# A change to a kernel

A Trainium2 kernel in Tile for eight cores. Each change is traced through the code before it is run; then its result is given, and at the end why.

## The inputs

From the reference program:

~~~python
kernel_name = 'mk_decoder_postln_d1_seqx_r4_f30bfd'
~~~

The reference program's inputs, by name, type and shape, before any split over the cores:

~~~text
x: bfloat16 [4, 512, 256]
ctx_1024: bfloat16 [4, 64, 256]
L0_attn_w_q: bfloat16 [256, 256]
L0_attn_w_k: bfloat16 [256, 256]
L0_attn_w_v: bfloat16 [256, 256]
L0_attn_w_o: bfloat16 [256, 256]
L0_xattn_wq: bfloat16 [256, 256]
L0_xattn_bq: bfloat16 [256]
L0_xattn_wk: bfloat16 [256, 256]
L0_xattn_bk: bfloat16 [256]
L0_xattn_wv: bfloat16 [256, 256]
L0_xattn_bv: bfloat16 [256]
L0_xattn_wo: bfloat16 [256, 256]
L0_xattn_bo: bfloat16 [256]
L0_ffn_router_w: bfloat16 [8, 256]
L0_ffn_w1: bfloat16 [8, 1024, 256]
L0_ffn_w2: bfloat16 [8, 256, 1024]
~~~

## The kernel

This version passes the check below.

~~~python
import concourse.bass as bass
import concourse.tile as tile
from concourse import mybir
from concourse.masks import make_identity
BF = mybir.dt.bfloat16
F32 = mybir.dt.float32
I32 = mybir.dt.int32
ALU = mybir.AluOpType
ACT = mybir.ActivationFunctionType
AX = mybir.AxisListType
ET = mybir.EngineType
EIGHT = ("core_a", "core_b", "hbm")
FOUR = ("core_a", "core_b")
def input_shard_spec():
    return {
        "x": (FOUR, None, None),
        "ctx_1024": (FOUR, None, None),
        "L0_ffn_w1": (EIGHT, None, None),
        "L0_ffn_w2": (EIGHT, None, None),
    }
def kernel(tc, ins, outs):
    nc = tc.nc
    out = outs[0]
    x, ctx = ins["x"], ins["ctx_1024"]
    pid = nc.sync.partition_id()
    half = pid % 2
    V, A, G, PE = nc.vector, nc.scalar, nc.gpsimd, nc.tensor
    with tc.tile_pool(name="w", bufs=1) as W, tc.tile_pool(name="s", bufs=2) as S, tc.tile_pool(name="e", bufs=6) as E, \
            tc.tile_pool(name="h", bufs=4) as H, tc.tile_pool(name="p", bufs=1, space=bass.MemoryType.PSUM) as P:
        def psS():
            return P.tile([128, 1024], F32, name="ps_s", tag="s", bufs=2)
        def psM(dt=F32):
            return P.tile([128, 512 if dt == F32 else 1024], dt, name="ps_m", tag="m", bufs=3)
        def psO():
            return P.tile([128, 512], F32, name="ps_o", tag="o", bufs=1)
        xin = W.tile([128, 4, 256], BF, name="xin")
        sw = W.tile([128, 4, 2, 256], BF, name="sw")
        xw = W.tile([128, 4, 2, 256], BF, name="xw")
        w1n = W.tile([128, 8, 256], BF, name="w1n")
        w2n = W.tile([128, 2, 1024], BF, name="w2n")
        ctxn = W.tile([64, 256], BF, name="ctxn")
        rwn = W.tile([8, 256], BF, name="rwn")
        bqk = W.tile([128, 2, 2], BF, name="bqk")
        bv = W.tile([1, 256], BF, name="bv")
        bob = W.tile([128, 256], BF, name="bob")
        for i, n in ((1, "k"), (0, "q"), (2, "v"), (3, "o")):
            A.dma_start(out=sw[:, i], in_=ins["L0_attn_w_" + n].rearrange("(c p) d -> p c d", p=128))
        nc.sync.dma_start(out=xin[:, 0:2, :], in_=x[0, bass.ds(half * 256, 256), :].rearrange("(c p) d -> p c d", p=128))
        nc.sync.dma_start(out=xin[:, 2:4, :], in_=x[0, bass.ds((1 - half) * 256, 256), :].rearrange("(c p) d -> p c d", p=128))
        nc.sync.dma_start(out=w1n[:], in_=ins["L0_ffn_w1"][0].rearrange("(c p) d -> p c d", p=128))
        nc.sync.dma_start(out=w2n[:], in_=ins["L0_ffn_w2"][0].rearrange("(c p) d -> p c d", p=128))
        nc.sync.dma_start(out=ctxn[:], in_=ctx[0])
        for i, n in ((1, "k"), (2, "v"), (0, "q"), (3, "o")):
            nc.sync.dma_start(out=xw[:, i], in_=ins["L0_xattn_w" + n].rearrange("(c p) d -> p c d", p=128))
        for i, n in enumerate(("q", "k")):
            nc.sync.dma_start(out=bqk[:, i], in_=ins["L0_xattn_b" + n].rearrange("(c p) -> p c", p=128))
        nc.sync.dma_start(out=bv[:], in_=ins["L0_xattn_bv"].rearrange("(o d) -> o d", o=1))
        nc.sync.dma_start(out=bob[:], in_=ins["L0_xattn_bo"].rearrange("(o d) -> o d", o=1).to_broadcast([128, 256]))
        nc.sync.dma_start(out=rwn[:], in_=ins["L0_ffn_router_w"][:, :])
        pi = W.tile([128, 1], I32, name="pi")
        G.iota(pi[:], pattern=[[0, 1]], base=0, channel_multiplier=1)
        ident = W.tile([128, 128], BF, name="ident")
        make_identity(nc, ident[:])
        cg = W.tile([128, 8, 16], F32, name="cg")
        G.iota(cg[:], pattern=[[1, 8], [0, 16]], base=0, channel_multiplier=0, allow_small_or_imprecise_dtypes=True)
        pg = W.tile([128, 1], I32, name="pg")
        V.tensor_scalar(pg[:], pi[:], 4, None, op0=ALU.logical_shift_right)
        pgx = W.tile([128, 1], I32, name="pgx")
        V.tensor_scalar(pgx[:], pg[:], 1, None, op0=ALU.bitwise_xor)
        pb = W.tile([128, 1], I32, name="pb")
        V.tensor_scalar(pb[:], pg[:], 1, None, op0=ALU.bitwise_and)
        pgf = W.tile([128, 2], F32, name="pgf")
        V.tensor_copy(pgf[:, 0:1], pg[:])
        V.tensor_copy(pgf[:, 1:2], pgx[:])
        msk = W.tile([128, 2], F32, name="msk")
        V.tensor_copy(msk[:, 1:2], pb[:])
        V.tensor_scalar(msk[:, 0:1], pb[:], -1.0, 1.0, op0=ALU.mult, op1=ALU.add)
        omsk = W.tile([128, 2], F32, name="omsk")
        V.tensor_scalar(omsk[:], msk[:], -0.0625, 0.0625, op0=ALU.mult, op1=ALU.add)
        mhalf = W.tile([128, 2], F32, name="mhalf")
        V.tensor_scalar(mhalf[:], msk[:], -0.5, None, op0=ALU.mult)
        bswm = W.tile([128, 2, 128], BF, name="bswm")
        cgf = cg[:].rearrange("p a b -> p (a b)")
        for par in range(2):
            V.tensor_scalar(bswm[:, par, :], cgf, pgf[:, 1:2], mhalf[:, par:par + 1], op0=ALU.is_equal, op1=ALU.mult)
        rowm = W.tile([128, 8], BF, name="rowm")
        V.tensor_scalar(rowm[:], cg[:, :, 0], pgf[:, 0:1], None, op0=ALU.is_equal)
        nhalf = W.tile([128, 1], F32, name="nhalf")
        G.memset(nhalf[:], -0.5)
        va = W.tile([128, 4, 16, 17], BF, name="va")
        G.memset(va[:, :, :, 16:17], 1.0)
        ones = W.tile([128, 128], BF, name="ones")
        G.memset(ones[:], 1.0)
        v2b = W.tile([128, 8, 2, 17], BF, name="v2b")
        G.memset(v2b[:], 0.0)
        G.memset(v2b[0:64, :, 0, 16:17], 1.0)
        G.memset(v2b[64:128, :, 1, 16:17], 1.0)
        tri = W.tile([128, 128], F32, name="tri")
        G.iota(tri[:], pattern=[[1, 128]], base=0, channel_multiplier=-1, allow_small_or_imprecise_dtypes=True)
        ups = W.tile([128, 128], BF, name="ups")
        V.tensor_scalar(ups[:], tri[:], 0.0, None, op0=ALU.is_gt)
        iof = W.tile([128, 128], F32, name="iof")
        G.iota(iof[:], pattern=[[1, 128]], base=1, channel_multiplier=0, allow_small_or_imprecise_dtypes=True)
        io1 = W.tile([128, 128], BF, name="io1")
        V.tensor_copy(io1[:], iof[:])
        NY = 3
        yS = [W.tile([128, 4, 128], BF, name=f"yS{i}") for i in range(NY)]
        for i in range(NY):
            G.memset(yS[i][:], 0.0)
        xT = W.tile([128, 2, 512], BF, name="xT")
        swT = W.tile([128, 4, 2, 256], BF, name="swT")
        kT = W.tile([128, 2, 2, 512], BF, name="kT")
        qT = W.tile([128, 2, 2, 256], BF, name="qT")
        aq = W.tile([128, 2, 256], BF, name="aq")
        qs = W.tile([128, 2, 256], BF, name="qs")
        blk = W.tile([128, 2, 2, 128], BF, name="blk")
        rec = W.tile([128, 4, 16], F32, name="rec")
        ctxT = W.tile([128, 2, 64], BF, name="ctxT")
        rwT = W.tile([128, 2, 8], BF, name="rwT")
        k2T = W.tile([128, 2, 64], BF, name="k2T")
        k2b = W.tile([128, 2, 8, 64], BF, name="k2b")
        bqf = W.tile([128, 2, 2], F32, name="bqf")
        x2 = W.tile([128, 2, 256], BF, name="x2")
        Pm = W.tile([128, 2, 8, 128], BF, name="Pm")
        Pw = W.tile([128, 2, 8, 128], BF, name="Pw")
        GT = W.tile([128, 2, 8, 128], BF, name="GT")
        xg = W.tile([128, 8, 2, 2, 128], BF, name="xg")
        wown = W.tile([128, 4096], BF, name="wown")
        wall = W.tile([128, 8, 4096], BF, name="wall")
        res = W.tile([128, 2, 256], BF, name="res")
        rall = [W.tile([128, 8, 256], BF, name=f"rall{t}") for t in range(2)]
        def transposes(ps, srcs, w=128):
            for i, s in enumerate(srcs):
                p = s.shape[0]
                PE.transpose(ps[:s.shape[1], i * w:i * w + p], s, ident[:p, :p])
        def swtr(i, copy):
            ps = psM(BF)
            transposes(ps, [sw[:, i, t, c * 128:(c + 1) * 128] for c in range(2) for t in range(2)])
            copy(swT[:, i].rearrange("p c d -> p (c d)"), ps[:, 0:512])
        swtr(1, V.tensor_copy)
        ps = psM(BF)
        transposes(ps, [xin[:, t, c * 128:(c + 1) * 128] for c in range(2) for t in range(2)])
        A.copy(xT[:, :, 0:256], ps[:, 0:512].rearrange("p (c q) -> p c q", c=2))
        swtr(0, V.tensor_copy)
        ps = psM(BF)
        transposes(ps, [xin[:, 2 + t, c * 128:(c + 1) * 128] for c in range(2) for t in range(2)])
        A.copy(xT[:, :, 256:512], ps[:, 0:512].rearrange("p (c q) -> p c q", c=2))
        def qkprep(c):
            pk = psM()
            for k in range(2):
                PE.matmul(pk[:], swT[:, 1, k, c * 128:(c + 1) * 128], xT[:, k, :], start=k == 0, stop=k == 1)
            pq = psM()
            for k in range(2):
                PE.matmul(pq[:, 0:256], swT[:, 0, k, c * 128:(c + 1) * 128], xT[:, k, 0:256], start=k == 0, stop=k == 1)
            km = S.tile([128, 1], F32, name="km")
            V.tensor_reduce(km[:], pk[:], axis=AX.X, op=ALU.max, apply_absolute_value=True)
            A.activation(aq[:, c, :], pq[:, 0:256], ACT.Abs)
            A.copy(qs[:, c, :], pq[:, 0:256])
            V.tensor_scalar(blk[:, c].rearrange("p a b -> p (a b)"), bswm[:].rearrange("p a b -> p (a b)"), km[:], None, op0=ALU.mult)
            A.activation(kT[:, c, 0, :], pk[:], ACT.Identity, bias=omsk[:, 0:1], scale=msk[:, 0:1])
            pb = psM()
            for par in range(2):
                PE.matmul(pb[:, par * 256:par * 256 + 256], blk[:, c, par, :], aq[:, c, :], start=True, stop=True)
            for par in range(2):
                V.scalar_tensor_tensor(qT[:, c, par, :], qs[:, c, :], msk[:, par:par + 1], pb[:, par * 256:par * 256 + 256], op0=ALU.mult, op1=ALU.add)
                if par == 0:
                    if c == 0:
                        A.activation(kT[:, c, 1, :], pk[:], ACT.Identity, bias=omsk[:, 1:2], scale=msk[:, 1:2])
                    else:
                        V.tensor_scalar(kT[:, c, 1, :], pk[:], msk[:, 1:2], omsk[:, 1:2], op0=ALU.mult, op1=ALU.add)
        def scores(t, c):
            es = {}
            for par in range(2):
                for jj in range(2):
                    ps = psS()
                    for kt in range(4):
                        for j2 in range(2):
                            j = jj * 2 + j2
                            PE.matmul(ps[:, j2 * 512 + kt * 128:j2 * 512 + kt * 128 + 128], kT[32 * j:32 * j + 32, c, par, kt * 128:(kt + 1) * 128],
                                      qT[32 * j:32 * j + 32, c, par, t * 128:(t + 1) * 128], start=True, stop=True)
                    e = E.tile([128, 2, 4, 128], BF, name="e")
                    A.activation(e[:].rearrange("p a b c -> p (a b c)"), ps[:], ACT.Exp, scale=0.25)
                    es[par, jj] = e
            return es
        def norm(po, a, t, kind, h0, n):
            v = po.rearrange("p (h d) -> p h d", d=17)
            r = rec[:, kind * 2 + t, h0:h0 + n]
            V.reciprocal(r, v[:, :, 16])
            V.tensor_tensor(a.rearrange("p (h d) -> p h d", d=16), v[:, :, 0:16], r.unsqueeze(2).to_broadcast([128, n, 16]), op=ALU.mult)
        def av(t, c, es, a, aT):
            po = psO()
            for par in range(2):
                for jj in range(2):
                    for j2 in range(2):
                        h = 4 * jj + 2 * j2 + par
                        for kt in range(4):
                            PE.matmul(po[:, h * 17:h * 17 + 17], es[par, jj][:, j2, kt, :], va[:, kt, c * 8 + h, :], start=kt == 0, stop=kt == 3)
            norm(po[:, 0:136], a[:, c * 128:(c + 1) * 128], t, 0, c * 8, 8)
            pt = psM(BF)
            transposes(pt, [a[:, c * 128:(c + 1) * 128]])
            V.tensor_copy(aT[:, c, :], pt[:, 0:128])
        def ln(src, resid, dst):
            r = S.tile([128, 256], F32, name="ln_r")
            V.tensor_tensor(r[:], src, resid, op=ALU.add)
            st = S.tile([128, 6], F32, name="ln_st")
            V.bn_stats(st[:], r[:])
            mv = S.tile([128, 2], F32, name="ln_mv")
            V.bn_aggr(mv[:], st[:])
            rs = S.tile([128, 1], F32, name="ln_rs")
            G.tensor_scalar(rs[:], mv[:, 1:2], 1e-5, None, op0=ALU.add)
            G.tensor_tensor(rs[:], rs[:], nhalf[:], op=ALU.pow)
            V.tensor_scalar(dst, r[:], mv[:, 0:1], rs[:], op0=ALU.subtract, op1=ALU.mult)
        def chain(t, aT):
            ps = psM()
            for k in range(2):
                PE.matmul(ps[:, 0:256], aT[:, k, :], swT[:, 3, k, :], start=k == 0, stop=k == 1)
            x1 = S.tile([128, 256], BF, name="x1")
            ln(ps[:, 0:256], xin[:, t, :], x1[:])
            x1b = S.tile([128, 256], F32, name="x1b")
            G.tensor_tensor(x1b[:], x1[:], bob[:], op=ALU.add)
            pt = psM(BF)
            transposes(pt, [x1[:, 0:128], x1[:, 128:256]])
            x1T = S.tile([128, 2, 128], BF, name="x1T")
            V.tensor_copy(x1T[:].rearrange("p a b -> p (a b)"), pt[:, 0:256])
            pq = psM()
            for c in range(2):
                for k in range(2):
                    PE.matmul(pq[:, c * 128:c * 128 + 128], xw[:, 0, k, c * 128:(c + 1) * 128], x1T[:, k, :], start=k == 0, stop=k == 1)
            q2T = S.tile([128, 2, 128], BF, name="q2T")
            e2 = S.tile([128, 8, 128], BF, name="e2")
            for c in range(2):
                V.tensor_scalar(q2T[:, c, :], pq[:, c * 128:c * 128 + 128], bqf[:, 0, c:c + 1], None, op0=ALU.add)
                px = psM()
                for j in range(4):
                    PE.matmul(px[:, j * 128:j * 128 + 128], k2b[:, c, 2 * j:2 * j + 2, :].rearrange("p a b -> p (a b)"), q2T[:, c, :], start=True, stop=True)
                A.activation(e2[:, c * 4:c * 4 + 4, :].rearrange("p a b -> p (a b)"), px[:], ACT.Exp, scale=0.25)
            po = psM()
            for cj in range(8):
                PE.matmul(po[:, cj * 34:cj * 34 + 34], e2[:, cj, :], v2b[:, cj].rearrange("p a b -> p (a b)"), start=True, stop=True)
            a2 = S.tile([128, 256], BF, name="a2")
            norm(po[:, 0:272], a2[:], t, 1, 0, 16)
            pt = psM(BF)
            transposes(pt, [a2[:, 0:128], a2[:, 128:256]])
            a2T = S.tile([128, 2, 128], BF, name="a2T")
            V.tensor_copy(a2T[:].rearrange("p a b -> p (a b)"), pt[:, 0:256])
            ps = psM()
            for k in range(2):
                PE.matmul(ps[:, 0:256], a2T[:, k, :], xw[:, 3, k, :], start=k == 0, stop=k == 1)
            ln(ps[:, 0:256], x1b[:], x2[:, t, :])
            pt = psM(BF)
            transposes(pt, [x2[:, t, 0:128], x2[:, t, 128:256]])
            x2T = S.tile([128, 2, 128], BF, name="x2T")
            V.tensor_copy(x2T[:].rearrange("p a b -> p (a b)"), pt[:, 0:256])
            pr = psM()
            for k in range(2):
                PE.matmul(pr[:, 0:8], x2T[:, k, :], rwT[:, k, :], start=k == 0, stop=k == 1)
            lg = S.tile([128, 8], F32, name="lg")
            V.tensor_copy(lg[:], pr[:, 0:8])
            m8 = S.tile([128, 8], F32, name="m8")
            V.max(m8[:], lg[:])
            cnt = S.tile([128, 8], BF, name="cnt")
            V.tensor_scalar(cnt[:], lg[:], m8[:, 1:2], None, op0=ALU.is_ge)
            pc = psM()
            PE.matmul(pc[:, 0:8], ups[:], cnt[:], start=True, stop=True)
            PE.matmul(pc[:, 8:16], ones[:], cnt[:], start=True, stop=True)
            pos = S.tile([128, 8], F32, name="pos")
            V.scalar_tensor_tensor(pos[:], pc[:, 0:8], 1.0, cnt[:], op0=ALU.add, op1=ALU.mult)
            if t == 0:
                V.tensor_scalar(c0[:], pc[0:1, 8:16], 1.0, None, op0=ALU.max)
            else:
                V.tensor_tensor(nreg[:], pc[0:1, 8:16], c0[:], op=ALU.max)
            nm = S.tile([128, 1], F32, name="nm")
            V.tensor_scalar(nm[:], m8[:, 0:1], -1.0, None, op0=ALU.mult)
            pe = S.tile([128, 8], F32, name="pe")
            zs = S.tile([128, 1], F32, name="zs")
            A.activation(pe[:], lg[:], ACT.Exp, bias=nm[:], accum_out=zs[:])
            for q in range(2):
                for e in range(4 * q, 4 * q + 4):
                    V.tensor_scalar(Pm[:, t, e, :], io1[:], pos[:, e:e + 1], None, op0=ALU.is_equal)
                for k in range(2):
                    pd = psM()
                    PE.matmul(pd[:], x2[:, t, k * 128:(k + 1) * 128], Pm[:, t, 4 * q:4 * q + 4, :].rearrange("p a b -> p (a b)"), start=True, stop=True)
                    (V.tensor_copy if k == 0 or t == 0 else A.copy)(xg[:, 4 * q:4 * q + 4, k, t, :], pd[:].rearrange("p (e s) -> p e s", e=4))
            V.reciprocal(zs[:], zs[:])
            wr = S.tile([128, 8], F32, name="wr")
            V.tensor_scalar(wr[:], pe[:], zs[:], None, op0=ALU.mult)
            for e in range(8):
                V.tensor_scalar(Pw[:, t, e, :], io1[:], pos[:, e:e + 1], wr[:, e:e + 1], op0=ALU.is_equal, op1=ALU.mult)
            pt = psM(BF)
            transposes(pt, [Pw[:, t, e, :] for e in range(8)])
            V.tensor_copy(GT[:, t].rearrange("p a b -> p (a b)"), pt[:])
        c0 = W.tile([1, 8], F32, name="c0")
        nreg = W.tile([1, 8], I32, name="nreg")
        at = [S.tile([128, 256], BF, name="at") for _ in range(2)]
        aT = [S.tile([128, 2, 128], BF, name="aT") for _ in range(2)]
        qkprep(0)
        es = scores(0, 0)
        swtr(2, V.tensor_copy)
        for g in range(2):
            ps = psM()
            for i in range(2):
                kt = 2 * g + i
                for k in range(2):
                    PE.matmul(ps[:, i * 256:i * 256 + 256], xT[:, k, kt * 128:(kt + 1) * 128], swT[:, 2, k, :], start=k == 0, stop=k == 1)
            V.tensor_copy(va[:, 2 * g:2 * g + 2, :, 0:16], ps[:].rearrange("p (t h d) -> p t h d", t=2, d=16))
        qkprep(1)
        av(0, 0, es, at[0], aT[0])
        es = scores(0, 1)
        for j in range(2):
            ps = psM(BF)
            transposes(ps, [w1n[:, t, j * 128:(j + 1) * 128] for t in range(8)])
            V.tensor_copy(wown[:, j * 1024:(j + 1) * 1024], ps[:])
        for j in range(2):
            ps = psM(BF)
            transposes(ps, [w2n[:, c, h * 128:(h + 1) * 128] for h in range(j * 4, j * 4 + 4) for c in range(2)])
            V.tensor_copy(wown[:, 2048 + j * 1024:2048 + (j + 1) * 1024], ps[:])
        with tc.collective(replica_groups=[list(range(8))], shared_outs=[wall[:]], sems=1, stream="w") as cc:
            (recv,) = cc.sems
            inc = cc.remote_dma_broadcast_einops(wall[:], wown[:], remote_sem=recv, repeat="R p f -> S p R f")
            cc.wait_inc(recv, inc, acquire=[wall[:]])
        av(0, 1, es, at[0], aT[0])
        swtr(3, V.tensor_copy)
        ps = psM(BF)
        for c in range(2):
            PE.transpose(ps[:, c * 64:c * 64 + 64], ctxn[:, c * 128:(c + 1) * 128], ident[0:64, 0:64])
            PE.transpose(ps[:, 128 + c * 8:136 + c * 8], rwn[:, c * 128:(c + 1) * 128], ident[0:8, 0:8])
        V.tensor_copy(ctxT[:].rearrange("p a b -> p (a b)"), ps[:, 0:128])
        V.tensor_copy(rwT[:].rearrange("p a b -> p (a b)"), ps[:, 128:144])
        V.tensor_copy(bqf[:], bqk[:])
        ps = psM()
        for c in range(2):
            for k in range(2):
                PE.matmul(ps[:, c * 64:c * 64 + 64], xw[:, 1, k, c * 128:(c + 1) * 128], ctxT[:, k, :], start=k == 0, stop=k == 1)
            V.tensor_scalar(k2T[:, c, :], ps[:, c * 64:c * 64 + 64], bqf[:, 1, c:c + 1], None, op0=ALU.add)
            V.tensor_tensor(k2b[:, c], k2T[:, c, :].unsqueeze(1).to_broadcast([128, 8, 64]), rowm[:].unsqueeze(2).to_broadcast([128, 8, 64]), op=ALU.mult)
        ps = psM()
        for r in range(2):
            o = ps[r * 64:r * 64 + 64, 0:256]
            for k in range(2):
                PE.matmul(o, ctxT[:, k, :], xw[:, 2, k, :], start=k == 0, stop=False)
            PE.matmul(o, ones[0:1, 0:64], bv[:], start=False, stop=True)
            pv = o.rearrange("p (s r d) -> p s r d", s=8, r=2)
            V.tensor_copy(v2b[r * 64:r * 64 + 64, :, r, 0:16], pv[:, :, r, :])
        chain(0, aT[0])
        for c in range(2):
            es = scores(1, c)
            av(1, c, es, at[1], aT[1])
        chain(1, aT[1])
        SR = {}
        for et, eng, d in ((ET.PE, PE, 2), (ET.Activation, A, 8), (ET.DVE, V, 4)):
            _, ns = nc.values_load_multi_w_load_instructions(nreg[0:1, :], engines=[et], min_val=0, max_val=128, skip_runtime_bounds_check_because="a tile has 128 tokens")
            SR[et] = [eng.shape_register(e) for e in range(8)]
            for g in range(2):
                eng.move_shape(SR[et][g * 4:g * 4 + 4], [[(1, ns[g * 4 + i]), (128, d)] for i in range(4)])
        w1T = wall[:, :, 0:2048].rearrange("p e (k h) -> p e k h", k=2)
        w2T = wall[:, :, 2048:4096].rearrange("p e (h d) -> p e h d", h=8)
        acc = psO()
        for e in range(8):
            rp, ra, rv = SR[ET.PE][e], SR[ET.Activation][e], SR[ET.DVE][e]
            py = psM()
            pyv = py[:].rearrange("p (c t s) -> p c t s", c=2, t=2)
            hts = []
            for hq in range(2):
                ph = psS()
                phv = ph[:].rearrange("p (i t s) -> p i t s", i=4, t=2)
                for i in range(4):
                    hc = hq * 4 + i
                    for k in range(2):
                        PE.matmul(phv[:, i].shape_from_register(rp), w1T[:, e, k, hc * 128:hc * 128 + 128], xg[:, e, k].shape_from_register(rp), start=k == 0, stop=k == 1)
                hT = H.tile([128, 8, 128], BF, name="hT")
                A.activation(hT[:].shape_from_register(ra), ph[:].rearrange("p (a s) -> p a s", s=128).shape_from_register(ra), ACT.Gelu)
                hts.append(hT)
            for hq in range(2):
                for i in range(4):
                    hc = hq * 4 + i
                    for c in range(2):
                        PE.matmul(pyv[:, c].shape_from_register(rp), w2T[:, e, hc, c * 128:c * 128 + 128], hts[hq][:, 2 * i:2 * i + 2, :].shape_from_register(rp),
                                  start=(hc == 0 and c == 0), stop=hc == 7, skip_group_check=True)
            ys = yS[e % NY]
            V.tensor_copy(ys[:].shape_from_register(rv), py[:].rearrange("p (a s) -> p a s", s=128).shape_from_register(rv))
            pt = psM(BF)
            transposes(pt, [ys[:, c * 2 + t, :] for t in range(2) for c in range(2)])
            yv = S.tile([128, 2, 256], BF, name="yv")
            V.tensor_copy(yv[:].rearrange("p a b -> p (a b)"), pt[:, 0:512])
            for t in range(2):
                PE.matmul(acc[:, t * 256:t * 256 + 256], GT[:, t, e, :], yv[:, t, :], start=(e == 0 and t == 0), stop=e == 7, skip_group_check=True)
        of = out.rearrange("b s d -> (b s) d").rearrange("(r t p) d -> p r t d", r=8, t=2)
        for t in range(2):
            ln(acc[:, t * 256:t * 256 + 256], x2[:, t, :], res[:, t, :])
            with tc.collective(replica_groups=[list(range(8))], shared_outs=[rall[t][:]], sems=1, stream=f"r{t}") as cc:
                (recv,) = cc.sems
                inc = cc.remote_dma_broadcast_einops(rall[t][:], res[:, t, :], remote_sem=recv, repeat="R p f -> S p R f")
                cc.wait_inc(recv, inc, acquire=[rall[t][:]])
            nc.sync.dma_start(out=of[:, :, t, :], in_=rall[t][:])
~~~

## The check

Each version is built for the chip and then run in the instruction-level simulator with its race detector on. The run must end, and the outputs must be finite and agree with the reference within bounds. A version can fail by a data race, a semaphore race, a deadlock, NaN or inf, wrong values, a read of memory that it has not written, or a refusal by the build. The simulator fills memory that was never written with NaN and refuses most reads of bytes that still belong to an earlier tile. Tile gives a tile its slot at its first write; tiles of one tag take their slots in the order in which the code first writes them, while other ready work may be reordered; a deadlock over slots is found when the kernel is built.

## Change 1, to the kernel above

~~~diff
--- before.py
+++ after.py
@@ -22,18 +22,21 @@
     nc = tc.nc
     out = outs[0]
     x, ctx = ins["x"], ins["ctx_1024"]
-    pid = nc.sync.partition_id()
-    half = pid % 2
+    half = nc.sync.partition_id() % 2
+    qoff = (nc.tensor.partition_id() % 2) * 256
     V, A, G, PE = nc.vector, nc.scalar, nc.gpsimd, nc.tensor
     with tc.tile_pool(name="w", bufs=1) as W, tc.tile_pool(name="s", bufs=2) as S, tc.tile_pool(name="e", bufs=6) as E, \
             tc.tile_pool(name="h", bufs=4) as H, tc.tile_pool(name="p", bufs=1, space=bass.MemoryType.PSUM) as P:
         def psS():
             return P.tile([128, 1024], F32, name="ps_s", tag="s", bufs=2)
         def psM(dt=F32):
-            return P.tile([128, 512 if dt == F32 else 1024], dt, name="ps_m", tag="m", bufs=3)
-        def psO():
-            return P.tile([128, 512], F32, name="ps_o", tag="o", bufs=1)
+            return P.tile([128, 512 if dt == F32 else 1024], dt, name="ps_m", tag="m", bufs=2)
+        def psO(dt=F32):
+            return P.tile([128, 512 if dt == F32 else 1024], dt, name="ps_o", tag="o", bufs=2)
+        def psL(dt=F32):
+            return P.tile([128, 1024 if dt == F32 else 2048], dt, name="ps_l", tag="s", bufs=2)
         xin = W.tile([128, 4, 256], BF, name="xin")
+        xown = W.tile([128, 2, 256], BF, name="xown")
         sw = W.tile([128, 4, 2, 256], BF, name="sw")
         xw = W.tile([128, 4, 2, 256], BF, name="xw")
         w1n = W.tile([128, 8, 256], BF, name="w1n")
@@ -45,10 +48,11 @@
         bob = W.tile([128, 256], BF, name="bob")
         for i, n in ((1, "k"), (0, "q"), (2, "v"), (3, "o")):
             A.dma_start(out=sw[:, i], in_=ins["L0_attn_w_" + n].rearrange("(c p) d -> p c d", p=128))
-        nc.sync.dma_start(out=xin[:, 0:2, :], in_=x[0, bass.ds(half * 256, 256), :].rearrange("(c p) d -> p c d", p=128))
-        nc.sync.dma_start(out=xin[:, 2:4, :], in_=x[0, bass.ds((1 - half) * 256, 256), :].rearrange("(c p) d -> p c d", p=128))
+        for i in range(2):
+            nc.sync.dma_start(out=xin[:, 2 * i:2 * i + 2, :], in_=x[0, 256 * i:256 * i + 256, :].rearrange("(c p) d -> p c d", p=128))
         nc.sync.dma_start(out=w1n[:], in_=ins["L0_ffn_w1"][0].rearrange("(c p) d -> p c d", p=128))
         nc.sync.dma_start(out=w2n[:], in_=ins["L0_ffn_w2"][0].rearrange("(c p) d -> p c d", p=128))
+        nc.sync.dma_start(out=xown[:], in_=x[0, bass.ds(half * 256, 256), :].rearrange("(c p) d -> p c d", p=128))
         nc.sync.dma_start(out=ctxn[:], in_=ctx[0])
         for i, n in ((1, "k"), (2, "v"), (0, "q"), (3, "o")):
             nc.sync.dma_start(out=xw[:, i], in_=ins["L0_xattn_w" + n].rearrange("(c p) d -> p c d", p=128))
@@ -57,6 +61,7 @@
         nc.sync.dma_start(out=bv[:], in_=ins["L0_xattn_bv"].rearrange("(o d) -> o d", o=1))
         nc.sync.dma_start(out=bob[:], in_=ins["L0_xattn_bo"].rearrange("(o d) -> o d", o=1).to_broadcast([128, 256]))
         nc.sync.dma_start(out=rwn[:], in_=ins["L0_ffn_router_w"][:, :])
+        A.preload_act_table_set("natural_log_exp_and_others")
         pi = W.tile([128, 1], I32, name="pi")
         G.iota(pi[:], pattern=[[0, 1]], base=0, channel_multiplier=1)
         ident = W.tile([128, 128], BF, name="ident")
@@ -87,6 +92,11 @@
         V.tensor_scalar(rowm[:], cg[:, :, 0], pgf[:, 0:1], None, op0=ALU.is_equal)
         nhalf = W.tile([128, 1], F32, name="nhalf")
         G.memset(nhalf[:], -0.5)
+        epst = W.tile([128, 1], F32, name="epst")
+        G.memset(epst[:], 1e-5)
+        kc = W.tile([1, 5], I32, name="kc")
+        for i, v in enumerate((1, 128, 2, 8, 4)):
+            G.memset(kc[:, i:i + 1], v)
         va = W.tile([128, 4, 16, 17], BF, name="va")
         G.memset(va[:, :, :, 16:17], 1.0)
         ones = W.tile([128, 128], BF, name="ones")
@@ -149,9 +159,9 @@
             pk = psM()
             for k in range(2):
                 PE.matmul(pk[:], swT[:, 1, k, c * 128:(c + 1) * 128], xT[:, k, :], start=k == 0, stop=k == 1)
-            pq = psM()
-            for k in range(2):
-                PE.matmul(pq[:, 0:256], swT[:, 0, k, c * 128:(c + 1) * 128], xT[:, k, 0:256], start=k == 0, stop=k == 1)
+            pq = psO()
+            for k in range(2):
+                PE.matmul(pq[:, 0:256], swT[:, 0, k, c * 128:(c + 1) * 128], xT[:, k, bass.ds(qoff, 256)], start=k == 0, stop=k == 1)
             km = S.tile([128, 1], F32, name="km")
             V.tensor_reduce(km[:], pk[:], axis=AX.X, op=ALU.max, apply_absolute_value=True)
             A.activation(aq[:, c, :], pq[:, 0:256], ACT.Abs)
@@ -196,10 +206,10 @@
                         for kt in range(4):
                             PE.matmul(po[:, h * 17:h * 17 + 17], es[par, jj][:, j2, kt, :], va[:, kt, c * 8 + h, :], start=kt == 0, stop=kt == 3)
             norm(po[:, 0:136], a[:, c * 128:(c + 1) * 128], t, 0, c * 8, 8)
-            pt = psM(BF)
+            pt = psO(BF)
             transposes(pt, [a[:, c * 128:(c + 1) * 128]])
             V.tensor_copy(aT[:, c, :], pt[:, 0:128])
-        def ln(src, resid, dst):
+        def ln(src, resid, dst, on_act=False):
             r = S.tile([128, 256], F32, name="ln_r")
             V.tensor_tensor(r[:], src, resid, op=ALU.add)
             st = S.tile([128, 6], F32, name="ln_st")
@@ -207,22 +217,27 @@
             mv = S.tile([128, 2], F32, name="ln_mv")
             V.bn_aggr(mv[:], st[:])
             rs = S.tile([128, 1], F32, name="ln_rs")
-            G.tensor_scalar(rs[:], mv[:, 1:2], 1e-5, None, op0=ALU.add)
-            G.tensor_tensor(rs[:], rs[:], nhalf[:], op=ALU.pow)
+            if on_act:
+                A.activation(rs[:], mv[:, 1:2], ACT.Ln, bias=epst[:])
+                A.activation(rs[:], rs[:], ACT.Exp, scale=-0.5)
+            else:
+                G.tensor_scalar(rs[:], mv[:, 1:2], 1e-5, None, op0=ALU.add)
+                G.tensor_tensor(rs[:], rs[:], nhalf[:], op=ALU.pow)
             V.tensor_scalar(dst, r[:], mv[:, 0:1], rs[:], op0=ALU.subtract, op1=ALU.mult)
         def chain(t, aT):
-            ps = psM()
+            pool = psL if t else psM
+            ps = pool()
             for k in range(2):
                 PE.matmul(ps[:, 0:256], aT[:, k, :], swT[:, 3, k, :], start=k == 0, stop=k == 1)
             x1 = S.tile([128, 256], BF, name="x1")
-            ln(ps[:, 0:256], xin[:, t, :], x1[:])
+            ln(ps[:, 0:256], xown[:, t, :], x1[:], t == 1)
             x1b = S.tile([128, 256], F32, name="x1b")
             G.tensor_tensor(x1b[:], x1[:], bob[:], op=ALU.add)
-            pt = psM(BF)
+            pt = pool(BF)
             transposes(pt, [x1[:, 0:128], x1[:, 128:256]])
             x1T = S.tile([128, 2, 128], BF, name="x1T")
             V.tensor_copy(x1T[:].rearrange("p a b -> p (a b)"), pt[:, 0:256])
-            pq = psM()
+            pq = pool()
             for c in range(2):
                 for k in range(2):
                     PE.matmul(pq[:, c * 128:c * 128 + 128], xw[:, 0, k, c * 128:(c + 1) * 128], x1T[:, k, :], start=k == 0, stop=k == 1)
@@ -230,28 +245,28 @@
             e2 = S.tile([128, 8, 128], BF, name="e2")
             for c in range(2):
                 V.tensor_scalar(q2T[:, c, :], pq[:, c * 128:c * 128 + 128], bqf[:, 0, c:c + 1], None, op0=ALU.add)
-                px = psM()
+                px = pool()
                 for j in range(4):
                     PE.matmul(px[:, j * 128:j * 128 + 128], k2b[:, c, 2 * j:2 * j + 2, :].rearrange("p a b -> p (a b)"), q2T[:, c, :], start=True, stop=True)
-                A.activation(e2[:, c * 4:c * 4 + 4, :].rearrange("p a b -> p (a b)"), px[:], ACT.Exp, scale=0.25)
-            po = psM()
+                A.activation(e2[:, c * 4:c * 4 + 4, :].rearrange("p a b -> p (a b)"), px[:, 0:512], ACT.Exp, scale=0.25)
+            po = pool()
             for cj in range(8):
                 PE.matmul(po[:, cj * 34:cj * 34 + 34], e2[:, cj, :], v2b[:, cj].rearrange("p a b -> p (a b)"), start=True, stop=True)
             a2 = S.tile([128, 256], BF, name="a2")
             norm(po[:, 0:272], a2[:], t, 1, 0, 16)
-            pt = psM(BF)
+            pt = pool(BF)
             transposes(pt, [a2[:, 0:128], a2[:, 128:256]])
             a2T = S.tile([128, 2, 128], BF, name="a2T")
             V.tensor_copy(a2T[:].rearrange("p a b -> p (a b)"), pt[:, 0:256])
-            ps = psM()
+            ps = pool()
             for k in range(2):
                 PE.matmul(ps[:, 0:256], a2T[:, k, :], xw[:, 3, k, :], start=k == 0, stop=k == 1)
-            ln(ps[:, 0:256], x1b[:], x2[:, t, :])
-            pt = psM(BF)
+            ln(ps[:, 0:256], x1b[:], x2[:, t, :], t == 1)
+            pt = pool(BF)
             transposes(pt, [x2[:, t, 0:128], x2[:, t, 128:256]])
             x2T = S.tile([128, 2, 128], BF, name="x2T")
             V.tensor_copy(x2T[:].rearrange("p a b -> p (a b)"), pt[:, 0:256])
-            pr = psM()
+            pr = pool()
             for k in range(2):
                 PE.matmul(pr[:, 0:8], x2T[:, k, :], rwT[:, k, :], start=k == 0, stop=k == 1)
             lg = S.tile([128, 8], F32, name="lg")
@@ -260,35 +275,65 @@
             V.max(m8[:], lg[:])
             cnt = S.tile([128, 8], BF, name="cnt")
             V.tensor_scalar(cnt[:], lg[:], m8[:, 1:2], None, op0=ALU.is_ge)
-            pc = psM()
+            pc = pool()
             PE.matmul(pc[:, 0:8], ups[:], cnt[:], start=True, stop=True)
             PE.matmul(pc[:, 8:16], ones[:], cnt[:], start=True, stop=True)
             pos = S.tile([128, 8], F32, name="pos")
-            V.scalar_tensor_tensor(pos[:], pc[:, 0:8], 1.0, cnt[:], op0=ALU.add, op1=ALU.mult)
             if t == 0:
                 V.tensor_scalar(c0[:], pc[0:1, 8:16], 1.0, None, op0=ALU.max)
             else:
                 V.tensor_tensor(nreg[:], pc[0:1, 8:16], c0[:], op=ALU.max)
+                shapes()
+            V.scalar_tensor_tensor(pos[:], pc[:, 0:8], 1.0, cnt[:], op0=ALU.add, op1=ALU.mult)
             nm = S.tile([128, 1], F32, name="nm")
-            V.tensor_scalar(nm[:], m8[:, 0:1], -1.0, None, op0=ALU.mult)
             pe = S.tile([128, 8], F32, name="pe")
             zs = S.tile([128, 1], F32, name="zs")
-            A.activation(pe[:], lg[:], ACT.Exp, bias=nm[:], accum_out=zs[:])
-            for q in range(2):
-                for e in range(4 * q, 4 * q + 4):
+            if t == 0:
+                V.tensor_scalar(nm[:], m8[:, 0:1], -1.0, None, op0=ALU.mult)
+                A.activation(pe[:], lg[:], ACT.Exp, bias=nm[:], accum_out=zs[:])
+                for q in range(2):
+                    for e in range(4 * q, 4 * q + 4):
+                        V.tensor_scalar(Pm[:, t, e, :], io1[:], pos[:, e:e + 1], None, op0=ALU.is_equal)
+                    for k in range(2):
+                        pd = pool()
+                        PE.matmul(pd[:, 0:512], x2[:, t, k * 128:(k + 1) * 128], Pm[:, t, 4 * q:4 * q + 4, :].rearrange("p a b -> p (a b)"), start=True, stop=True)
+                        V.tensor_copy(xg[:, 4 * q:4 * q + 4, k, t, :], pd[:, 0:512].rearrange("p (e s) -> p e s", e=4))
+            else:
+                for e in range(8):
                     V.tensor_scalar(Pm[:, t, e, :], io1[:], pos[:, e:e + 1], None, op0=ALU.is_equal)
-                for k in range(2):
+                    if e == 0:
+                        V.tensor_scalar(nm[:], m8[:, 0:1], -1.0, None, op0=ALU.mult)
+                        A.activation(pe[:], lg[:], ACT.Exp, bias=nm[:], accum_out=zs[:])
+                        A.preload_act_table(ACT.Gelu)
                     pd = psM()
-                    PE.matmul(pd[:], x2[:, t, k * 128:(k + 1) * 128], Pm[:, t, 4 * q:4 * q + 4, :].rearrange("p a b -> p (a b)"), start=True, stop=True)
-                    (V.tensor_copy if k == 0 or t == 0 else A.copy)(xg[:, 4 * q:4 * q + 4, k, t, :], pd[:].rearrange("p (e s) -> p e s", e=4))
+                    for k in range(2):
+                        PE.matmul(pd[:, k * 128:k * 128 + 128].shape_from_register(SR1[ET.PE][e]), x2[:, t, k * 128:(k + 1) * 128],
+                                  Pm[:, t, e, :].shape_from_register(SR1[ET.PE][e]), start=True, stop=True)
+                    V.tensor_copy(xg[:, e, :, t, :], pd[:, 0:256].rearrange("p (k s) -> p k s", k=2))
             V.reciprocal(zs[:], zs[:])
             wr = S.tile([128, 8], F32, name="wr")
             V.tensor_scalar(wr[:], pe[:], zs[:], None, op0=ALU.mult)
             for e in range(8):
                 V.tensor_scalar(Pw[:, t, e, :], io1[:], pos[:, e:e + 1], wr[:, e:e + 1], op0=ALU.is_equal, op1=ALU.mult)
-            pt = psM(BF)
+            pt = pool(BF)
             transposes(pt, [Pw[:, t, e, :] for e in range(8)])
-            V.tensor_copy(GT[:, t].rearrange("p a b -> p (a b)"), pt[:])
+            V.tensor_copy(GT[:, t].rearrange("p a b -> p (a b)"), pt[:, 0:1024])
+        SR, SR1 = {}, {}
+        def shapes():
+            why = "a tile has 128 tokens"
+            for et, eng, d in ((ET.PE, PE, 2), (ET.Activation, A, 3), (ET.DVE, V, 4)):
+                one, big, dim = KC[et][0], KC[et][1], KC[et][d]
+                _, ns = nc.values_load_multi_w_load_instructions(nreg[0:1, :], engines=[et], min_val=0, max_val=128, skip_runtime_bounds_check_because=why)
+                SR[et] = [eng.shape_register(e) for e in range(8)]
+                for g in range(2):
+                    eng.move_shape(SR[et][g * 4:g * 4 + 4], [[(one, ns[g * 4 + i]), (big, dim), (one, one), (one, one)] for i in range(4)])
+                if et == ET.PE:
+                    SR1[et] = [eng.shape_register(8 + e) for e in range(8)]
+                    for g in range(2):
+                        eng.move_shape(SR1[et][g * 4:g * 4 + 4], [[(one, ns[g * 4 + i]), (one, one), (one, one), (one, one)] for i in range(4)])
+        KC = {}
+        for et in (ET.PE, ET.Activation, ET.DVE):
+            KC[et] = nc.values_load_multi_w_load_instructions(kc[0:1, :], engines=[et], min_val=1, max_val=128, skip_runtime_bounds_check_because="constants")[1]
         c0 = W.tile([1, 8], F32, name="c0")
         nreg = W.tile([1, 8], I32, name="nreg")
         at = [S.tile([128, 256], BF, name="at") for _ in range(2)]
@@ -326,7 +371,7 @@
             PE.transpose(ps[:, 128 + c * 8:136 + c * 8], rwn[:, c * 128:(c + 1) * 128], ident[0:8, 0:8])
         V.tensor_copy(ctxT[:].rearrange("p a b -> p (a b)"), ps[:, 0:128])
         V.tensor_copy(rwT[:].rearrange("p a b -> p (a b)"), ps[:, 128:144])
-        V.tensor_copy(bqf[:], bqk[:])
+        G.tensor_copy(bqf[:], bqk[:])
         ps = psM()
         for c in range(2):
             for k in range(2):
@@ -341,52 +386,82 @@
             PE.matmul(o, ones[0:1, 0:64], bv[:], start=False, stop=True)
             pv = o.rearrange("p (s r d) -> p s r d", s=8, r=2)
             V.tensor_copy(v2b[r * 64:r * 64 + 64, :, r, 0:16], pv[:, :, r, :])
-        chain(0, aT[0])
         for c in range(2):
             es = scores(1, c)
             av(1, c, es, at[1], aT[1])
+        chain(0, aT[0])
         chain(1, aT[1])
-        SR = {}
-        for et, eng, d in ((ET.PE, PE, 2), (ET.Activation, A, 8), (ET.DVE, V, 4)):
-            _, ns = nc.values_load_multi_w_load_instructions(nreg[0:1, :], engines=[et], min_val=0, max_val=128, skip_runtime_bounds_check_because="a tile has 128 tokens")
-            SR[et] = [eng.shape_register(e) for e in range(8)]
-            for g in range(2):
-                eng.move_shape(SR[et][g * 4:g * 4 + 4], [[(1, ns[g * 4 + i]), (128, d)] for i in range(4)])
         w1T = wall[:, :, 0:2048].rearrange("p e (k h) -> p e k h", k=2)
         w2T = wall[:, :, 2048:4096].rearrange("p e (h d) -> p e h d", h=8)
         acc = psO()
-        for e in range(8):
-            rp, ra, rv = SR[ET.PE][e], SR[ET.Activation][e], SR[ET.DVE][e]
-            py = psM()
-            pyv = py[:].rearrange("p (c t s) -> p c t s", c=2, t=2)
-            hts = []
-            for hq in range(2):
-                ph = psS()
-                phv = ph[:].rearrange("p (i t s) -> p i t s", i=4, t=2)
-                for i in range(4):
-                    hc = hq * 4 + i
-                    for k in range(2):
-                        PE.matmul(phv[:, i].shape_from_register(rp), w1T[:, e, k, hc * 128:hc * 128 + 128], xg[:, e, k].shape_from_register(rp), start=k == 0, stop=k == 1)
-                hT = H.tile([128, 8, 128], BF, name="hT")
-                A.activation(hT[:].shape_from_register(ra), ph[:].rearrange("p (a s) -> p a s", s=128).shape_from_register(ra), ACT.Gelu)
-                hts.append(hT)
-            for hq in range(2):
-                for i in range(4):
-                    hc = hq * 4 + i
-                    for c in range(2):
-                        PE.matmul(pyv[:, c].shape_from_register(rp), w2T[:, e, hc, c * 128:c * 128 + 128], hts[hq][:, 2 * i:2 * i + 2, :].shape_from_register(rp),
-                                  start=(hc == 0 and c == 0), stop=hc == 7, skip_group_check=True)
-            ys = yS[e % NY]
-            V.tensor_copy(ys[:].shape_from_register(rv), py[:].rearrange("p (a s) -> p a s", s=128).shape_from_register(rv))
-            pt = psM(BF)
-            transposes(pt, [ys[:, c * 2 + t, :] for t in range(2) for c in range(2)])
+        hts, pys = {}, {}
+        for t in range(2):
+            PE.matmul(acc[:, t * 256:t * 256 + 256], ident[:], x2[:, t, :], start=t == 0, stop=False, skip_group_check=True)
+        def up(e, hq):
+            rp, ra = SR[ET.PE][e], SR[ET.Activation][e]
+            ph = psS()
+            phv = ph[:].rearrange("p (i t s) -> p i t s", i=4, t=2)
+            for i in range(4):
+                hc = hq * 4 + i
+                for k in range(2):
+                    PE.matmul(phv[:, i].shape_from_register(rp), w1T[:, e, k, hc * 128:hc * 128 + 128], xg[:, e, k].shape_from_register(rp), start=k == 0, stop=k == 1)
+            hT = H.tile([128, 8, 128], BF, name="hT")
+            A.activation(hT[:].shape_from_register(ra), ph[:].rearrange("p (a s) -> p a s", s=128).shape_from_register(ra), ACT.Gelu)
+            hts[e, hq] = hT
+        def down(e, hq):
+            rp = SR[ET.PE][e]
+            if hq == 0:
+                pys[e] = psM()
+            pyv = pys[e][:].rearrange("p (c t s) -> p c t s", c=2, t=2)
+            for i in range(4):
+                hc = hq * 4 + i
+                for c in range(2):
+                    PE.matmul(pyv[:, c].shape_from_register(rp), w2T[:, e, hc, c * 128:c * 128 + 128], hts[e, hq][:, 2 * i:2 * i + 2, :].shape_from_register(rp),
+                              start=(hc == 0 and c == 0), stop=hc == 7, skip_group_check=True)
+            if hq == 1:
+                ys = yS[e % NY]
+                V.tensor_copy(ys[:].shape_from_register(SR[ET.DVE][e]), pys[e][:].rearrange("p (a s) -> p a s", s=128).shape_from_register(SR[ET.DVE][e]))
+        yvs = {}
+        def flip(e):
+            pt = psO(BF)
+            transposes(pt, [yS[e % NY][:, c * 2 + t, :] for t in range(2) for c in range(2)])
             yv = S.tile([128, 2, 256], BF, name="yv")
-            V.tensor_copy(yv[:].rearrange("p a b -> p (a b)"), pt[:, 0:512])
+            if e < 7:
+                V.tensor_copy(yv[:].rearrange("p a b -> p (a b)"), pt[:, 0:512])
+            else:
+                for t in range(2):
+                    V.tensor_copy(yv[:, t, :], pt[:, t * 256:t * 256 + 256])
+            yvs[e] = yv
+        def comb(e):
             for t in range(2):
-                PE.matmul(acc[:, t * 256:t * 256 + 256], GT[:, t, e, :], yv[:, t, :], start=(e == 0 and t == 0), stop=e == 7, skip_group_check=True)
+                PE.matmul(acc[:, t * 256:t * 256 + 256], GT[:, t, e, :], yvs[e][:, t, :], start=False, stop=e == 7, skip_group_check=True)
+        with tc.manual_schedule(engines={ET.PE, ET.Activation}):
+            up(0, 0)
+            up(0, 1)
+            for e in range(8):
+                if e < 7:
+                    up(e + 1, 0)
+                if e > 0:
+                    flip(e - 1)
+                down(e, 0)
+                if e < 7:
+                    up(e + 1, 1)
+                if e > 0:
+                    comb(e - 1)
+                down(e, 1)
+            flip(7)
+            comb(7)
         of = out.rearrange("b s d -> (b s) d").rearrange("(r t p) d -> p r t d", r=8, t=2)
+        mv = S.tile([128, 2, 2], F32, name="mv3")
+        rs = S.tile([128, 2], F32, name="rs3")
         for t in range(2):
-            ln(acc[:, t * 256:t * 256 + 256], x2[:, t, :], res[:, t, :])
+            st = S.tile([128, 6], F32, name="ln_st")
+            V.bn_stats(st[:], acc[:, t * 256:t * 256 + 256])
+            V.bn_aggr(mv[:, t, :], st[:])
+        G.tensor_scalar(rs[:], mv[:, :, 1], 1e-5, None, op0=ALU.add)
+        G.tensor_tensor(rs[:], rs[:], nhalf[:].to_broadcast([128, 2]), op=ALU.pow)
+        for t in range(2):
+            V.tensor_scalar(res[:, t, :], acc[:, t * 256:t * 256 + 256], mv[:, t, 0:1], rs[:, t:t + 1], op0=ALU.subtract, op1=ALU.mult)
             with tc.collective(replica_groups=[list(range(8))], shared_outs=[rall[t][:]], sems=1, stream=f"r{t}") as cc:
                 (recv,) = cc.sems
                 inc = cc.remote_dma_broadcast_einops(rall[t][:], res[:, t, :], remote_sem=recv, repeat="R p f -> S p R f")
~~~

### Trace

1. The diff, in order.
 - Prologue: `half` stays on the sync engine; a new `qoff` is read on TensorE.
 - PSUM tags: `m` goes 3→2 slots, `o` goes 1→2, and `psL` shares tag `s` (2 slots of 4 KiB).
 - Loads: `xin` is in global order; new tile `xown` [128,2,256] holds this core's half. A table-set preload is added.
 - Constants: `epst` and `kc` [1,5] I32.
 - `qkprep`: `pq` moves to `psO`, with moving operand `xT[:, k, bass.ds(qoff, 256)]`. `av`: `pt` moves to `psO(BF)`.
 - `ln`: an optional Ln/Exp path. `chain`: pool `psL` for t=1, `psM` for t=0; residual is `xown`.
 - `chain`, dispatch: for t=1, per-expert `pd` written through `SR1`; `shapes()` is called inside.
 - `bqf` copy moves to GpSimd; `chain(0)` moves after `scores(1, c)`.
 - MoE loop: split into `up/down/flip/comb` under a manual schedule; `acc` is seeded by identity matmuls; the final norm reads `acc`.

2. PSUM space. Tag `s` takes 2 × 2 banks, `m` 2 × 1, `o` 2 × 1, which makes 8. `psL(BF)` has 2048 × 2 = 4096 bytes, the same two banks as the F32 form. The eight transposes of `Pw` end at column 1024 × 2 B = 2048, so they stay in the first bank. The space fits exactly.

3. Input order. Does the query half still match its residual? Keys and values now use global token order through `xT` in both `kT` and `va`, so the `kt` index agrees on both sides. Queries use columns `qoff`..`qoff+255`, with `qoff` 0 or 256, inside the 512 columns that the two `A.copy` instructions write. `xown` loads rows `half * 256`, the same half, and `ln(ps[:, 0:256], xown[:, t, :], ...)` uses it. Consistent.

4. Slots in `qkprep`, `av` and `chain(0)`. `pk` and `pb` occupy the two `m` slots while `pq` sits in `o`; `pk` is freed by the second `kT` write, which needs only `pk` after the DVE ops before it. In `av`, `po` and `pt` take the two `o` slots, and `norm` reads `po` before `pt` is needed. In `chain(0)`, `pq` and `px` (c=0) fill `m`; `px` (c=1) needs `px` (c=0) to be released by its Exp, or `pq` by the second `q2T`. Neither waits for `px` (c=1). No cycle.

5. Shapes and registers. `KC` is filled from `kc` = (1,128,2,8,4), so PE has index 2 → 2, Activation index 3 → 8 and DVE index 4 → 4. These equal the old constants 2, 8 and 4. The two added dims are (1,1). `SR`, `SR1`, `shapes` and `KC` are bound before `chain(1, aT[1])` calls `shapes()`, and `chain(0)` has written `c0` by then. `nreg` = max(c0, count of t=1), with `c0` at least 1, so each count n lies in 1..128. How many shape registers exist and how the builder accepts register steps, the Trainium skill does not say.

6. The new dispatch for t=1. Writers of `pd`:
 `PE.matmul(pd[:, k * 128:k * 128 + 128].shape_from_register(SR1[ET.PE][e]), ...)` for k=0 and k=1.
 `SR1` entry e is [(1, n_e), (1,1), (1,1), (1,1)], so the matmul writes n_e columns from column 0 and n_e columns from column 128. The reader is
 `V.tensor_copy(xg[:, e, :, t, :], pd[:, 0:256].rearrange("p (k s) -> p k s", k=2))`.
 This reader has no shape register: it reads all 256 columns. Question: who writes columns n_e..127 and 128+n_e..255 of this `pd`?

7. Numbers. `cnt` marks two experts per token, so a 128-token tile has 256 marks over 8 experts, 32 on average. For all n_e to be 128, both tiles' maxima would have to be 128 for every expert, but one tile has only 256 marks and two tiles 512, while eight experts at 128 need 1024. Hence at least four experts have n_e < 128 for any data. With n_e = 40, for example, columns 40..127 and 168..255 are read unwritten, on all 128 partitions.

8. Is anything else covering those bytes? `pd = psM()` is a fresh tile for each e; no memset and no other matmul touches it. `start=True` clears bits, not data: the Trainium skill's PSUM page says that `first_mm` clears `has_written` over the bank and leaves the unwritten bytes with their old data. The bank last held an earlier `ps_m` tile, such as a `pd` of `chain(0)` filled over 512 columns (`pd[:, 0:512]`), or an earlier expert's `pd`. Thus the copy reads bytes that still belong to an earlier tile. The check refuses this.

9. Could the garbage be harmless? For values, yes: `xg[:, e, k].shape_from_register(rp)` in `up` reads only the first n_e slots of each t, so the stale columns never enter a product. But the read itself occurs in `tensor_copy` and is judged there. The t=0 branch differs: it writes `pd[:, 0:512]` with a full static matmul before its read. The expert-output path also differs: `yS` is a persistent tile zeroed by `G.memset(yS[i][:], 0.0)`, and `pys` is read through `SR[ET.DVE]`. Step 6 has neither protection.

10. The `acc` seed. The t=0 identity matmul has `start=True` and clears the bank's bits; t=1 has `start=False` on other columns, finds clear bits and overwrites. Every `comb` then adds with `start=False`. In the printed order t=0 comes first, and `x2[:, 0]` is ready earlier. The seed replaces the old residual add; bf16 times one into fp32 is exact.

11. MoE loop slots. First trip: `up(0,0)` and `up(0,1)` take both `s` slots; `up(1,0)` waits for the first Gelu; `down(0,0)` takes `pys[0]` in `m`. Middle, e=3: `up(4,0)` takes the `H` slot that `down(2,0)` released. `flip(2)` uses the one `o` slot besides `acc`, released by the `yv` copy, and `down(3,0)` takes the `m` slot left by `pys[1]`. Last: `flip(7)` after `down(7,1)`, then `comb(7)`. `yS[e % 3]` is rewritten at e+3, after `flip(e)` ran at e+1. No cycle, given that a slot comes from the free ones.

12. Remaining hunks. `G.tensor_copy(bqf...)` and the final `rs` ops use SBUF operands only, legal for GpSimd. `V.bn_stats` takes one PSUM input. `epst` is memset before its use as bias, and the Ln and Exp pair is ordered through `rs`. The final norm uses `mv[:, :, 1]` after both `bn_aggr` writes. These close.

13. Weighing. The routing, slots, constants and accumulation hold on the printed lines. The one fault is the 256-column read of `pd` after n_e-column writes. Step 7 makes it certain on every schedule for at least four experts, and it comes before the MoE loop. The forecast is a refused read of another tile's stale bytes; the remaining doubt is whether the simulator attributes register-shaped writes by their actual extent.

Verdict before the run: it reads memory that it has not written, or goes out of bounds (chance of passing: 17 in 100).

### Result

The version read memory that it had not written, or went out of bounds.

~~~text
concourse.bass_interp.WorkerFailure: Worker process crashed during simulation: 2 (exit code 1), 3 (exit code 1), 4 (exit code 1), 5 (exit code 1), 6 (exit code 1), 7 (exit code 1), 8 (exit code 1)
Worker 2 raised RuntimeError: Attempt to read data for psum tensor ps_m_1047 (id: 73) accessed memory that's potentially conflicting with
- ps_m_865 (line 33, id: 60)
(The other workers' errors are in this exception's `raised`, and on stderr.)
~~~

## Trying a fix

Steps 6 to 8 found it. `ps_m_1047` is likely a `pd` of `chain(1, aT[1])`, read over 256 columns after n_e-column writes; `ps_m_865`, allocated at line 33 in `psM`, is the earlier tile still owning the rest. Each `pd` needs those columns written before its copy.

~~~diff
--- before.py
+++ after.py
@@ -307,4 +307,5 @@
                         A.preload_act_table(ACT.Gelu)
                     pd = psM()
+                    V.memset(pd[:, 0:256], 0.0)
                     for k in range(2):
                         PE.matmul(pd[:, k * 128:k * 128 + 128].shape_from_register(SR1[ET.PE][e]), x2[:, t, k * 128:(k + 1) * 128],
~~~

The memset gives all 256 columns to the new `pd`; the register-shaped matmuls then overwrite their n_e columns, since `start=True` ignores the zeros. The copy reads only written bytes. PSUM space stays at 8 banks, and each memset waits only for the copy two experts back, so no cycle arises. The remaining risk is a second fault in the manually scheduled expert loop, which this run never reached, or in the `acc` seed. Chance of passing: 77 in 100.

The patched version passed the check.

The pass confirms that the bytes the copy reads beyond the matmuls' n_e columns were the fault; the patched version was not run on a chip. `V.memset` writes all 256 columns, and the narrowed matmuls stay. By the code neither the zeros nor the stale bytes that they replace enter a product, so the patch changes no output and only quiets the check. Given up: each expert's matmuls now wait for a VectorE write.

"waits only for the copy two experts back" is false for experts 0 and 1, whose slots last held tiles from before this loop.

## Why change 1 failed

The deciding rule is the check's own text, borne out by the message: most reads of bytes that still belong to an earlier tile are refused, this copy's among them, whatever later becomes of the values. Before the change, the dispatch wrote and read the whole `pd[:]` with static shapes, so no column was left over.

On a chip only the checker objects, by the code: `up` reads `xg` through `SR[ET.PE]`, n_e slots per t, so stale columns enter no product. The PSUM page says unwritten bytes keep old data and stay readable. Not run.

The trace in hindsight. The forecast was right. Step 6 decided it, and step 8 named the kind of tile that the message reports, an earlier `ps_m`.

Step 7 is false in "both tiles' maxima would have to be 128 for every expert": `nreg` is the larger of the two counts, so 128 in one tile suffices. At two marks per token, 512 marks allow at most four such experts, so "at least four" stands. "for any data" is false too: `op0=ALU.is_ge` also marks ties with the second maximum, so a token may mark more than two.

Step 10 leans on the printed order of the seed matmuls; the patched version keeps it and passed. Step 13's doubt over register-shaped extents is settled: the checker follows them.

To carry over. When a write to a tile is narrowed, as by a shape register, check that every reader of that tile reads only the written columns, or that something else has written the remaining columns it reads in that same tile first.
